# A change to a kernel

A Trainium2 kernel in raw Bass. Each change is traced through the code before it is run; then its result is given, and at the end why.

## The inputs

From the reference program:

~~~python
kernel_name = 'mk_adj_seq_d1_adj_r2_39fcec'
_drawn_inputs = setup_inputs
def setup_inputs(seed: int=0):
    np.random.seed(seed)
    _w = jnp.asarray
    def _rec_inputs():
        import jax
        import jax.numpy as jnp
        _gk = jax.random.key(seed)
        x = 0.0003765 + 1 * jax.random.normal(jax.random.fold_in(_gk, 1), (64, 128, 256), jnp.float32)
        _w = (1.0 + jnp.arange(128, dtype=jnp.float32)) ** (-0.5)
        _w = _w / _w.mean()
        _pij = jnp.clip(0.0625 * _w[:, None] * _w[None, :], 0.0, 1.0)
        _a = jax.random.uniform(jax.random.fold_in(_gk, 2), (64, 128, 128)) < _pij
        adj = _a.astype(jnp.int32)
        return (x, adj)
    x, adj = _rec_inputs()
    def _L0_gnn_setup():
        import jax, jax.numpy as jnp
        import numpy as np
        B, N, H, D = (8, 512, 256, 4)
        EPS = 1e-08
        LN_EPS = 1e-05
        def _linear(x, W, b):
            return x @ W.T + b
        key = jax.random.key(seed)
        ks = jax.random.split(key, 20)
        inp = {'adj': jax.random.randint(ks[0], (B, N, N), 0, D + 1, dtype=jnp.int32), 'relative_pos': jax.random.randint(ks[1], (B, N, N), 0, 16, dtype=jnp.int32), 'hid': jax.random.normal(ks[2], (B, N, H), dtype=jnp.float32), 'Wd': jax.random.normal(ks[3], (H, D * H), dtype=jnp.float32) * (1.0 / np.sqrt(D * H)), 'bd': jnp.zeros((H,), jnp.float32)}
        s = 1.0 / np.sqrt(H)
        for i, nm in enumerate(['ri', 'rh', 'zi', 'zh', 'ni', 'nh']):
            inp['W' + nm] = jax.random.normal(ks[4 + i], (H, H), dtype=jnp.float32) * s
            inp['b' + nm] = jnp.zeros((H,), jnp.float32)
        inp['gamma'] = jnp.ones((H,), jnp.float32)
        inp['beta'] = jnp.zeros((H,), jnp.float32)
        return inp
    _L0_gnn_all = _L0_gnn_setup()
    _L0_gnn_in = {k: v for k, v in _L0_gnn_all.items() if k in ('Wd', 'bd', 'Wri', 'bri', 'Wrh', 'brh', 'Wzi', 'bzi', 'Wzh', 'bzh', 'Wni', 'bni', 'Wnh', 'bnh', 'gamma', 'beta')}
    del _L0_gnn_all
    return {'x': x, 'adj': adj, 'L0_gnn_Wd': _L0_gnn_in['Wd'], 'L0_gnn_bd': _L0_gnn_in['bd'], 'L0_gnn_Wri': _L0_gnn_in['Wri'], 'L0_gnn_bri': _L0_gnn_in['bri'], 'L0_gnn_Wrh': _L0_gnn_in['Wrh'], 'L0_gnn_brh': _L0_gnn_in['brh'], 'L0_gnn_Wzi': _L0_gnn_in['Wzi'], 'L0_gnn_bzi': _L0_gnn_in['bzi'], 'L0_gnn_Wzh': _L0_gnn_in['Wzh'], 'L0_gnn_bzh': _L0_gnn_in['bzh'], 'L0_gnn_Wni': _L0_gnn_in['Wni'], 'L0_gnn_bni': _L0_gnn_in['bni'], 'L0_gnn_Wnh': _L0_gnn_in['Wnh'], 'L0_gnn_bnh': _L0_gnn_in['bnh'], 'L0_gnn_gamma': _L0_gnn_in['gamma'], 'L0_gnn_beta': _L0_gnn_in['beta']}
def setup_inputs(seed=0):
    import zlib
    import numpy as np
    out = dict(_drawn_inputs(seed))
    spreads = {'L0_gnn_bd': (0.0, 0.1),
     'L0_gnn_bri': (0.0, 0.66),
     'L0_gnn_brh': (0.0, 0.615),
     'L0_gnn_bzi': (0.0, 0.1),
     'L0_gnn_bzh': (0.0, 0.1),
     'L0_gnn_bni': (0.0, 0.1),
     'L0_gnn_bnh': (0.0, 0.1),
     'L0_gnn_gamma': (1.0, 0.2),
     'L0_gnn_beta': (0.0, 0.1)}
    factors = {'L0_gnn_Wri': 2.797}
    for name, (base, spread) in spreads.items():
        noise = np.random.default_rng([zlib.crc32(name.encode()), seed]).standard_normal(out[name].shape)
        drawn = base * np.exp(spread * noise) if base else spread * noise
        out[name] = jnp.asarray(drawn.astype(out[name].dtype))
    for name, factor in factors.items():
        out[name] = (out[name] * factor).astype(out[name].dtype)
    return out
~~~

## The kernel

This version passes the check below. Parts that the changes do not touch are left out, as marked.

~~~python
import concourse.bass as bass
from concourse import mybir
from contextlib import ExitStack
GRAPHS, N, H, D = 64, 128, 256, 4
EPS, LN_EPS = 1e-8, 1e-5
HC = H // 128
PAIRS = GRAPHS // 2
LAG_GATES = 2
LAG_MIX = LAG_GATES + 1
LAG_NORM = LAG_MIX + 1
STEPS = PAIRS + LAG_NORM
XRING = 4
BODY = XRING
FIRST = 6
ROUNDS = 6
LAST = FIRST + ROUNDS * BODY
GATE = 3 * 128
A21, A22, A11, A12, S1, S3, S2, S4 = range(8)
# ... lines 19 to 24 stand in the diff
    ctx = ExitStack()
    with ctx:
        def sb(name, shape, dt=f32):
            return ctx.enter_context(nc.sbuf_tensor(name, shape, dt))
        def bank(name):
            return ctx.enter_context(nc.psum_tensor(name, [128, 512], f32))
        def sem(name):
            return ctx.enter_context(nc.semaphore(name))
        wd_hi = sb("wd_hi", [128, HC, D * H], f32r)
        wd_lo = sb("wd_lo", [128, HC, D * H], f32r)
        wx_hi = sb("wx_hi", [128, WBLOCKS, GATE], f32r)
        wx_lo = sb("wx_lo", [128, WBLOCKS, GATE], f32r)
        wo_hi = sb("wo_hi", [128, WBLOCKS, GATE], f32r)
        wo_lo = sb("wo_lo", [128, WBLOCKS, GATE], f32r)
# ... lines 39 to 41 left out
        bd_rows = sb("bd_rows", [128, H])
        vec_rows = sb("vec_rows", [128, 4 * H])
        gamma_rows, beta_rows = slice(2 * H, 3 * H), slice(3 * H, 4 * H)
# ... lines 45 to 48 left out
        x_f = sb("x_f", [128, 2, 8, N])
        x_hi = sb("x_hi", [128, XRING, 8, N], f32r)
        x_lo = sb("x_lo", [128, XRING, 8, N], f32r)
        adj_in = sb("adj_in", [128, 2, 2 * N], i32)
        x_rows = sb("x_rows", [128, 2, 2, H])
        masks = sb("masks", [128, 2, 2, D, N], f32r)
        y_hi = sb("y_hi", [128, 2, D * H], f32r)
        y_lo = sb("y_lo", [128, 2, D * H], f32r)
        counts = sb("counts", [128, 2, 2, D])
        rcount = sb("rcount", [128, 2, 2, D])
        ratio = sb("ratio", [128, 2, 2, 2])
        out_rows = sb("out_rows", [128, 2, H])
        o_sums = sb("o_sums", [128, 5, N])
        o_hi = sb("o_hi", [128, 2, 7, N], f32r)
        o_lo = sb("o_lo", [128, 2, 7, N], f32r)
        stats = sb("stats", [128, 2, 6])
        mean_var = sb("mean_var", [128, 2, 2])
        var_eps = sb("var_eps", [128, 2])
        rstd = sb("rstd", [128, 2])
        shared = sb("shared", [128, 8 * H + 2 * 8 * GATE])
        wd_f = shared[:, 0:8 * H].rearrange("p (c f) -> p c f", c=HC)
        wx_f = shared[:, 8 * H:8 * H + 8 * GATE].rearrange("p (b f) -> p b f", b=8)
        wo_f = shared[:, 8 * H + 8 * GATE:8 * H + 16 * GATE].rearrange("p (b f) -> p b f", b=8)
        def later(at, parts):
            return shared[:, at:at + parts * 512]
# ... lines 74 to 80 stand in the diff
        z_part = later(5632, 1)
        u3_sb = later(7168, 1)
        normed = later(6144, 2).rearrange("p (k g f) -> p k g f", k=2, g=2)
        more_vec = x_rows[:, :, :, :].rearrange("p k g f -> p (k g f)")
        y_bank = [bank("y_bank0"), bank("y_bank1")]
        p_bank = bank("p_bank")
        alpha = bank("alpha")
        beta = bank("beta")
        gamma = bank("gamma")
        t_bank = bank("t_bank")
        mix = bank("mix")
        x_loaded = [sem("x_loaded0"), sem("x_loaded1")]
        adj0_loaded = sem("adj0_loaded")
        adj_loaded = [sem("adj_loaded0"), sem("adj_loaded1")]
        rows_loaded = [sem("rows_loaded0"), sem("rows_loaded1")]
        wd_loaded = [sem(f"wd_loaded{t}") for t in range(2 * HC)]
        wx_loaded = sem("wx_loaded")
        wo_loaded = sem("wo_loaded")
# ... lines 99 to 104 left out
        banks_marked = sem("banks_marked")
        wd_hi_ready = sem("wd_hi_ready")
        wd_ready = sem("wd_ready")
        wx_sum = sem("wx_sum")
        wo_sum = sem("wo_sum")
# ... lines 110 to 125 stand in the diff
        rcount_ready = sem("rcount_ready")
        ratio_ready = sem("ratio_ready")
        y_done = [sem("y0_done"), sem("y1_done")]
        yhi_ready = [sem("yhi0_ready"), sem("yhi1_ready")]
        ylo_ready = [sem("ylo0_ready"), sem("ylo1_ready")]
        p_first = sem("p_first")
        p_scaled = sem("p_scaled")
        p_done = sem("p_done")
        half_ready = sem("half_ready")
# ... lines 135 to 151 left out
        p3_done = sem("p3_done")
# ... lines 153 to 160 left out
        pre_ready = sem("pre_ready")
# ... lines 162 to 166 left out
        mv_ready = sem("mv_ready")
        ve_ready = sem("ve_ready")
        rstd_ready = sem("rstd_ready")
        scaled_ready = sem("scaled_ready")
        result_ready = sem("result_ready")
# ... lines 172 to 179 left out
        def has_pair(k):
            return 0 <= k < PAIRS
        def half(b):
            return slice(b * 512, (b + 1) * 512)
        def split_lo(dst, full, hi):
            return dst, full, hi.bitcast(f32), ALU.subtract
        def label_masks(k, d):
            src = adj_in[:, k % 2, :].rearrange("p (g m) -> p g m", g=2)
            return masks[:, k % 2, :, d, :], src, float(d + 1), None, ALU.is_equal
# ... lines 189 to 192 left out
        def _(sp):
            def load_x(k, index):
                sp.dma_start(x_f[:, k % 2, 0:4, :], xT[index].rearrange("p (b n) -> p b n", b=4))\
                    .then_inc(x_loaded[k % 2], 16)
            def load_adj(k, index):
                sp.dma_start(adj_in[:, k % 2, :], adjT[index]).then_inc(adj_loaded[k % 2], 16)
            load_x(0, 0)
            load_wd(sp, 0, 0)
            load_wd(sp, 1, 0)
            load_wd(sp, 1, 1)
            sp.dma_start(bd_rows[:, :], bd.partition_broadcast(128)).then_inc(bd_loaded, 16)
            load_x(1, 1)
            for part, dst, signal in ((0, wx_f, wx_loaded), (1, wo_f, wo_loaded)):
                src = wgT[part].rearrange("p (b f) -> p b f", b=4)
                sp.dma_start(dst[:, 0:PLAIN, :], src[:, 0:PLAIN, :]).then_inc(signal, 16)
                sp.dma_start(dst[:, B12, :], src[:, PLAIN, :]).then_inc(signal, 16)
            load_adj(1, 1)
            sp.dma_start(vec_rows[:, :], vectors[0:4 * H].partition_broadcast(128)).then_inc(vec_loaded, 16)
# ... lines 211 to 217 stand in the diff
                k = i - LAG_GATES
                if has_pair(k):
                    if k == 0:
                        sp.wait_ge(bias_ready, 1)
                    if k >= 2:
                        sp.wait_ge(from_ready, up(k - 1))
                    sp.dma_start(x_rows[:, k % 2, :, :], x[up(k)].rearrange("p (g f) -> p g f", g=2))\
                        .then_inc(rows_loaded[k % 2], 16)
                j = i - LAG_NORM
                if has_pair(j):
                    sp.wait_ge(result_ready, up(2 * j + 2, 2))
                    sp.dma_start(out[up(j)].rearrange("p (g f) -> p g f", g=2), normed[:, j % 2, :, :])\
                        .then_inc(stored[j % 2], 16)
            run_steps(sp, step)
            for slot in range(2):
                sp.wait_ge(stored[slot], 16 * PAIRS // 2)
        @block.tensor
        def _(pe):
# ... lines 236 to 245 left out
            def step(i, up):
                q = i - LAG_GATES
                def y(g, b):
                    if not has_pair(i):
                        return
                    if b == 0 and g == 0:
                        if i == 0:
                            pe.wait_ge(xlo0_ready, 1)
                        else:
                            pe.wait_ge(xlo_ready, up(i))
                    if 2 * i + g >= 1:
                        pe.wait_ge(ylo_ready[b], up(2 * i + g, 2))
                    for c in range(HC):
# ... lines 259 to 261 left out
                        done = three_passes(y_bank[b][:, :], x_hi[:, i % XRING, blk, :], x_lo[:, i % XRING, blk, :],
# ... lines 263 to 265 left out
                def count(k):
                    pe.wait_ge(masks_ready, up(D * (k + 1), D))
                    if k >= 2:
                        pe.wait_ge(olo_ready, up(k - 1))
                    elif k == 1:
                        pe.wait_ge(counts_ready, 1)
                    for g in range(2):
                        halves = masks[:, k % 2, g, :, :].bitcast(bf16).rearrange("n d (m t) -> n d m t", t=2)
                        for d in range(D):
                            last = nc.tensor.matmul(t_bank[:, g * D + d:g * D + d + 1], halves[:, d, :, 1],
                                                    ones_bf[:, :], start=True, stop=True)
                    last.then_inc(count_done, 1)
                def p_part(k, g, second):
                    at = 2 * k + g
                    if second:
                        pe.wait_ge(p_scaled, up(2 * at + 2, 4))
                    else:
                        pe.wait_ge(ylo_ready[0], up(at + 1, 2))
                        pe.wait_ge(ylo_ready[1], up(at + 1, 2))
                        if at >= 1:
                            pe.wait_ge(out_ready, up(at, 2))
                    for b in range(2):
                        d = 2 * b + second
                        for part in (y_hi, y_lo):
                            first = not second and b == 0 and part is y_hi
                            last = nc.tensor.matmul(p_bank[:, b * H:(b + 1) * H], masks[:, k % 2, g, d, :],
                                                    part[:, g, d * H:(d + 1) * H], start=first,
                                                    stop=(part is y_lo),
                                                    skip_group_check=second or b == 1)
# ... lines 295 to 306 stand in the diff
                        pe.wait_ge(oslo_ready, up(q + 1))
                    return three_passes(dst[:, 128:512], o_hi[:, q % 2, left - 1, :], o_lo[:, q % 2, left - 1, :],
# ... lines 309 to 322 stand in the diff
                if has_pair(i - 1):
                    pe.wait_ge(out_ready, up(2 * i, 2))
                    if i < PAIRS:
                        pe.wait_ge(counts_ready, up(i + 1))
                    for g in range(2):
                        for c in range(HC):
                            last = nc.tensor.transpose(t_bank[:, (2 * g + c) * N:(2 * g + c + 1) * N],
                                                       out_rows[:, g, c * N:(c + 1) * N], ident[:, :])
                    last.then_inc(t_done, 1)
                if has_pair(q):
                    pe.wait_ge(beta_seeded, up(q + 1))
                    product(alpha, S2, T2).then_inc(p6_done, 1)
                    product(beta, A12, B21).then_inc(p2_done, 1)
# ... lines 336 to 340 left out
                if has_pair(q):
                    pe.wait_ge(u2_ready, up(q + 1))
                    product(alpha, S3, T3).then_inc(p7_done, 1)
# ... lines 344 to 346 left out
                if has_pair(q):
                    pe.wait_ge(u3_ready, up(q + 1))
                    product(alpha, A22, T4).then_inc(p4_done, 1)
                    pe.wait_ge(c22_ready, up(q + 1))
                    product(gamma, S4, B22).then_inc(p3_done, 1)
                if has_pair(i):
                    p_part(i, 1, False)
                if has_pair(i + 1):
                    count(i + 1)
# ... lines 356 to 377 stand in the diff
                        nc.scalar.activation(y_hi[:, g, half(b)], y_bank[b][:, :], ACT.Copy)\
                            .then_inc(yhi_ready[b], 1)
                def scale(k, g):
                    act.wait_ge(p_first, up(2 * k + g + 1, 2))
                    act.wait_ge(ratio_ready, up(k + 1))
                    for b in range(2):
                        nc.scalar.activation(p_bank[:, b * H:(b + 1) * H], p_bank[:, b * H:(b + 1) * H], ACT.Copy,
                                             scale=ratio[:, k % 2, g, b:b + 1]).then_inc(p_scaled, 1)
                if has_pair(i - 1):
                    scale(i - 1, 1)
                if has_pair(q):
                    if q >= 1:
                        act.wait_ge(c12_ready, up(q))
                    else:
                        act.wait_ge(bias_ready, 1)
                        act.wait_ge(banks_marked, 1)
# ... lines 394 to 401 stand in the diff
                        act.wait_ge(c11_ready, up(q))
                    nc.scalar.activation(beta[:, :], alpha[:, :], ACT.Copy).then_inc(beta_seeded, 1)
                if has_pair(m):
                    act.wait_ge(c11_ready, up(m + 1))
                    act.wait_ge(c21_ready, up(m + 1))
                    act.wait_ge(c22_ready, up(m + 1))
                    act.wait_ge(c12_ready, up(m + 1))
                    if m >= 1:
                        act.wait_ge(zpart_ready, up(m))
# ... lines 411 to 417 stand in the diff
                    if m >= 1:
# ... lines 419 to 426 stand in the diff
                        act.wait_ge(p3_done, up(i - 2))
                    nc.scalar.activation(o_hi[:, (i - 1) % 2, 0:3, :],
                                         t_bank[:, N:4 * N].rearrange("p (b n) -> p b n", b=3), ACT.Relu)\
                        .then_inc(ohi_ready, 1)
                    if i >= 2:
                        act.wait_ge(osum_ready, up(4 * (i - 1), 4))
                    nc.scalar.activation(o_sums[:, A21, :], t_bank[:, 0:N], ACT.Relu).then_inc(relu_ready, 1)
                    nc.scalar.activation(t_bank[:, N:4 * N], t_bank[:, N:4 * N], ACT.Relu).then_inc(relu_ready, 1)
                if has_pair(q):
# ... lines 436 to 438 left out
                    nc.scalar.activation(u2_sb[:, :], alpha[:, :], ACT.Copy).then_inc(u2_ready, 1)
                    act.wait_ge(p2_done, up(q + 1))
                    if q >= 1:
                        act.wait_ge(pre_ready, up(q))
                        act.wait_ge(rz_ready, up(q))
                    nc.scalar.activation(c_sb[:, 1, 0, :], beta[:, :], ACT.Copy).then_inc(c11_ready, 1)
                if has_pair(i):
                    scale(i, 0)
                y_high(1, 0)
                if has_pair(q):
                    act.wait_ge(p7_done, up(q + 1))
# ... lines 450 to 475 stand in the diff
                        act.wait_ge(pre_ready, up(q))
                        act.wait_ge(rz_ready, up(q))
                    nc.scalar.activation(c_sb[:, 0, 0, :], alpha[:, :], ACT.Copy).then_inc(c21_ready, 1)
                if has_pair(i - 1):
# ... lines 480 to 484 left out
                    nc.scalar.activation(alpha[:, :], vec_rows[:, 0:512], ACT.Copy).then_inc(alpha_loaded, 1)
            run_steps(act, step)
        @block.vector
        def _(dve):
            dve.wait_ge(xhi_ready, 1)
            nc.vector.tensor_tensor(*split_lo(x_lo[:, 0, 0:4, :], x_f[:, 0, 0:4, :], x_hi[:, 0, 0:4, :]))\
                .then_inc(xlo0_ready, 1)
            for b in range(2):
                for c in range(HC):
                    dve.wait_ge(wd_hi_ready, b * HC + c + 1)
                    nc.vector.tensor_tensor(*split_lo(wd_lo[:, c, half(b)], wd_f[:, c, half(b)],
                                                      wd_hi[:, c, half(b)])).then_inc(wd_ready, 1)
            dve.wait_ge(adj0_loaded, 16)
            for d in range(D):
                nc.vector.tensor_scalar(*label_masks(0, d)).then_inc(masks_ready, 1)
            def step(i, up):
                q, m, j = i - LAG_GATES, i - LAG_MIX, i - LAG_NORM
                def y_low(g, b):
                    if has_pair(i):
                        dve.wait_ge(yhi_ready[b], up(2 * i + g + 1, 2))
                        nc.vector.tensor_tensor(*split_lo(y_lo[:, g, half(b)], y_bank[b][:, :], y_hi[:, g, half(b)]))\
                            .then_inc(ylo_ready[b], 1)
                def sum_labels(k, g):
                    dve.wait_ge(p_done, up(2 * k + g + 1, 2))
                    if k >= 1:
                        dve.wait_ge(t_done, up(k))
                    nc.vector.scalar_tensor_tensor(out_rows[:, g, :], p_bank[:, 0:H], rcount[:, k % 2, g, 1:2],
                                                   bd_rows[:, :], ALU.mult, ALU.add).then_inc(half_ready, 1)
# ... lines 513 to 530 stand in the diff
                        dve.wait_ge(mv_ready, up(2 * m, 2))
                    nc.vector.bn_stats(stats[:, g, :], mix[:, g * H:(g + 1) * H]).then_inc(stats_ready[g], 1)
                def norm_sums(g):
# ... lines 534 to 545 stand in the diff
                    for g in range(2):
                        dve.wait_ge(scaled_ready, up(2 * j + g + 1, 2))
                        nc.vector.scalar_tensor_tensor(normed[:, j % 2, g, :], mix[:, g * H:(g + 1) * H],
                                                       rstd[:, g:g + 1], vec_rows[:, beta_rows],
                                                       ALU.mult, ALU.add).then_inc(result_ready, 1)
# ... lines 551 to 566 stand in the diff
                    dve.wait_ge(rn_ready, up(m + 1))
# ... lines 568 to 582 stand in the diff
                    if i >= 2:
                        dve.wait_ge(oslo_ready, up(i - 1))
                    nc.vector.tensor_tensor(o_sums[:, S1 - 3, :], o_sums[:, A21, :], blocks[:, A22, :], ALU.add)\
                        .then_inc(osum_ready, 1)
                    nc.vector.tensor_tensor(o_sums[:, S3 - 3, :], o_sums[:, A21, :], blocks[:, A11, :], ALU.subtract)\
                        .then_inc(osum_ready, 1)
                    dve.wait_ge(osum_ready, up(4 * i - 2, 4))
                    nc.vector.tensor_tensor(o_sums[:, S2 - 3, :], o_sums[:, S1 - 3, :], blocks[:, A11, :],
                                            ALU.subtract).then_inc(osum_ready, 1)
                    dve.wait_ge(ohi_ready, up(i))
                    nc.vector.tensor_tensor(*split_lo(o_lo[:, (i - 1) % 2, 0:3, :], blocks[:, 1:4, :],
                                                      o_hi[:, (i - 1) % 2, 0:3, :])).then_inc(olo_ready, 1)
# ... lines 595 to 612 stand in the diff
                    if q >= 1:
                        dve.wait_ge(pre_ready, up(q))
                        dve.wait_ge(rz_ready, up(q))
                    nc.vector.tensor_tensor(c_sb[:, 0, 1, :], gamma[:, :], u3_sb[:, :], ALU.add).then_inc(c22_ready, 1)
# ... lines 617 to 625 left out
                if i == 0:
                    dve.wait_ge(wx_loaded, 32)
                    nc.vector.tensor_tensor(wx_f[:, T1, :], wx_f[:, B12, :], wx_f[:, B11, :], ALU.subtract)\
                        .then_inc(wx_sum, 1)
                    nc.vector.tensor_tensor(wx_f[:, T3, :], wx_f[:, B12, :], wx_f[:, B22, :], ALU.subtract)\
                        .then_inc(wx_sum, 1)
                    dve.wait_ge(wx_sum, 2)
                    nc.vector.tensor_tensor(wx_f[:, T2, :], wx_f[:, B22, :], wx_f[:, T1, :], ALU.subtract)\
                        .then_inc(wx_sum, 1)
# ... lines 635 to 640 stand in the diff
                        .then_inc(bias_part, 1)
                    nc.vector.tensor_tensor(more_vec[:, 128:GATE], more_vec[:, 128:GATE], more_vec[:, 768:1024],
                                            ALU.add).then_inc(bias_part, 1)
# ... lines 644 to 652 stand in the diff
                    if q >= 1:
# ... lines 654 to 661 stand in the diff
            nc.gpsimd.memset(zeros_bf[:, :], 0.0).then_inc(zeros_ready, 1)
            nc.gpsimd.memset(power[:, :], -0.5).then_inc(ident_zero, 1)
            nc.gpsimd.memset(ident[:, :], 0.0).then_inc(ident_zero, 1)
            load_wd(pool, 0, 1)
            pool.dma_start(adj_in[:, 0, :], adjT[0]).then_inc(adj0_loaded, 16)
            nc.gpsimd.memset(ones_bf[:, :], 1.0)
            nc.gpsimd.memset(ln_eps[:, :], LN_EPS)
# ... lines 669 to 699 stand in the diff
                    if m >= 1:
                        pool.wait_ge(zpart_ready, up(m))
                    nc.gpsimd.tensor_tensor(from_n[:, :], x_rows[:, m % 2, :, :].rearrange("p g f -> p (g f)"), n_sb[:, :],
                                            ALU.subtract).then_inc(from_ready, 1)
                    pool.wait_ge(from_ready, up(m + 1))
                    if m >= 1:
                        pool.wait_ge(mix_ready, up(m))
# ... lines 707 to 718 stand in the diff
                        .then_inc(wo_sum, 1)
                    nc.gpsimd.tensor_tensor(wo_f[:, T3, :], wo_f[:, B12, :], wo_f[:, B22, :], ALU.subtract)\
                        .then_inc(wo_sum, 1)
                    pool.wait_ge(wo_sum, 2)
                    nc.gpsimd.tensor_tensor(wo_f[:, T2, :], wo_f[:, B22, :], wo_f[:, T1, :], ALU.subtract)\
                        .then_inc(wo_sum, 1)
# ... lines 725 to 741 stand in the diff
                        .then_inc(ve_ready, 1)
                    if m >= 1:
                        pool.wait_ge(result_ready, up(2 * m, 2))
                    pool.wait_ge(ve_ready, up(m + 1))
                    nc.gpsimd.tensor_tensor(rstd[:, :], var_eps[:, :], power[:, :], ALU.pow).then_inc(rstd_ready, 1)
            run_steps(pool, step)
def kernel(x, adj, L0_gnn_Wd, L0_gnn_bd, L0_gnn_Wri, L0_gnn_bri, L0_gnn_Wrh, L0_gnn_brh, L0_gnn_Wzi, L0_gnn_bzi,
# ... lines 749 to 760 left out
    xT = np.asarray(x).reshape(PAIRS, 2, N, HC, 128).transpose(0, 4, 1, 3, 2).reshape(PAIRS, 128, 2 * HC * N)
    adjT = np.asarray(adj).reshape(PAIRS, 2, N, N).transpose(0, 3, 1, 2).reshape(PAIRS, N, 2 * N)
    rows = np.asarray(x).reshape(PAIRS, 2, N, H).transpose(0, 2, 1, 3).reshape(PAIRS, N, 2 * H)
    wd = np.asarray(L0_gnn_Wd).reshape(H, D, H).transpose(1, 0, 2).reshape(D * H, H)
# ... lines 765 to 779 left out
    args.append(nc.dram_tensor("out", (PAIRS, N, 2 * H), mybir.dt.float32, kind="ExternalOutput").ap())
    gnn_kernel(nc, *args)
    res = run_bass_kernel_spmd(nc, [{f"in_{n}": a for n, a in arrays.items()}], core_ids=[0])
    return res.results[0]["out"].reshape(PAIRS, N, 2, H).transpose(0, 2, 1, 3).reshape(GRAPHS, N, H)
~~~

## The check

Each version is built for the chip and then run in the instruction-level simulator with its race detector on. The run must end, and the outputs must be finite and agree with the reference within bounds. A version can fail by a data race, a semaphore race, a deadlock, NaN or inf, wrong values, a read of memory that it has not written, or a refusal by the build. The simulator fills memory that was never written with NaN and refuses most reads of bytes that still belong to an earlier tile.

## Change 1, to the kernel above

~~~diff
--- before.py
+++ after.py
@@ -19,6 +19,7 @@
 B11, B21, B22, T1, T2, T3, T4, B12 = range(8)
 WBLOCKS = 7
 PLAIN = 3
+ASKED = (B11, T1, T2, B21, T3, T4, B22)
 def gnn_kernel(nc, x, xT, adjT, wdT, wgT, bd, vectors, out):
     f32, f32r, bf16, i32 = mybir.dt.float32, mybir.dt.float32r, mybir.dt.bfloat16, mybir.dt.int32
     ALU, ACT = mybir.AluOpType, mybir.ActivationFunctionType
@@ -74,7 +75,6 @@
         c_sb = later(0, 4).rearrange("p (g j f) -> p g j f", g=2, j=2)
         rz_sb = later(2048, 2).rearrange("p (g j f) -> p g j f", g=2, j=2)
         u2_sb = later(3072, 1)
-        rn_sb = later(3584, 1)
         pre_n = later(4096, 1)
         n_sb = later(4608, 1)
         from_n = later(5120, 1)
@@ -110,16 +110,15 @@
         wx_hi_ready = sem("wx_hi_ready")
         wo_hi_ready = sem("wo_hi_ready")
         wx_ready = sem("wx_ready")
-        wo_plain_ready = sem("wo_plain_ready")
-        wo_sums_ready = sem("wo_sums_ready")
+        wo_ready = sem("wo_ready")
         bias_part = sem("bias_part")
         bias_ready = sem("bias_ready")
         xhi_ready = sem("xhi_ready")
         xlo0_ready = sem("xlo0_ready")
         xlo_ready = sem("xlo_ready")
         xsum_ready = sem("xsum_ready")
-        xshi_ready = sem("xshi_ready")
-        xslo_ready = sem("xslo_ready")
+        xshi0_ready = sem("xshi0_ready")
+        xslo0_ready = sem("xslo0_ready")
         masks_ready = sem("masks_ready")
         count_done = sem("count_done")
         counts_ready = sem("counts_ready")
@@ -211,7 +210,10 @@
             sp.dma_start(more_vec[:, :], vectors[4 * H:8 * H].partition_broadcast(128)).then_inc(vec_loaded, 16)
             def step(i, up):
                 if has_pair(i + 2):
-                    sp.wait_ge(xsum_ready, up(3 * i + 3, 3))
+                    if i == 0:
+                        sp.wait_ge(xslo0_ready, 1)
+                    else:
+                        sp.wait_ge(xlo_ready, up(i))
                     load_x(i, up(i + 2))
                     sp.wait_ge(masks_ready, up(D * (i + 1), D))
                     load_adj(i, up(i + 2))
@@ -295,12 +297,12 @@
                     last.then_inc(p_done if second else p_first, 1)
                 def product(dst, left, w):
                     slot = q % XRING
+                    if q == 0:
+                        pe.wait_ge(wx_ready, ASKED.index(w) + 1)
                     three_passes(dst[:, 0:GATE], x_hi[:, slot, left, :], x_lo[:, slot, left, :],
                                  wx_hi[:, w, :], wx_lo[:, w, :])
-                    if q == 0 and w <= B22:
-                        pe.wait_ge(wo_plain_ready, 1)
-                    elif q == 0:
-                        pe.wait_ge(wo_sums_ready, w - B22)
+                    if q == 0:
+                        pe.wait_ge(wo_ready, ASKED.index(w) + 1)
                     if w <= B22 and left != S4:
                         pe.wait_ge(olo_ready, up(q + 1))
                     else:
@@ -309,14 +311,13 @@
                                         wo_hi[:, w, :], wo_lo[:, w, :])
                 y(0, 0)
                 if has_pair(q):
-                    if q == 0:
-                        pe.wait_ge(wx_ready, 2)
                     pe.wait_ge(alpha_loaded, up(q + 1))
                     product(alpha, A11, B11).then_inc(p1_done, 1)
                 if has_pair(i - 1):
                     p_part(i - 1, 1, True)
                 if has_pair(q):
-                    pe.wait_ge(xslo_ready, up(q + 1))
+                    if q == 0:
+                        pe.wait_ge(xslo0_ready, 1)
                     pe.wait_ge(gamma_loaded, up(q + 1))
                     product(gamma, S1, T1).then_inc(p5_done, 1)
                 y(0, 1)
@@ -356,22 +357,31 @@
             run_steps(pe, step)
         @block.scalar
         def _(act):
-            def split_plain(k, slot_free, loaded):
-                act.wait_ge(x_loaded[k % 2], loaded)
-                if slot_free is not None:
-                    act.wait_ge(p3_done, slot_free)
-                nc.scalar.activation(x_hi[:, k % XRING, 0:4, :], x_f[:, k % 2, 0:4, :], ACT.Copy)\
-                    .then_inc(xhi_ready, 1)
             act.wait_ge(ident_zero, 1)
             nc.scalar.activation(warm[:, :], power[:, 0:1], ACT.Sigmoid)
-            split_plain(0, None, 16)
+            act.wait_ge(x_loaded[0], 16)
+            nc.scalar.activation(x_hi[:, 0, 0:4, :], x_f[:, 0, 0:4, :], ACT.Copy).then_inc(xhi_ready, 1)
             for b in range(2):
                 for c in range(HC):
                     act.wait_ge(wd_loaded[b * HC + c], 16)
                     nc.scalar.activation(wd_hi[:, c, half(b)], wd_f[:, c, half(b)], ACT.Copy)\
                         .then_inc(wd_hi_ready, 1)
+            act.wait_ge(xsum_ready, 3)
+            nc.scalar.activation(x_hi[:, 0, 4:8, :], x_f[:, 0, 4:8, :], ACT.Copy).then_inc(xshi0_ready, 1)
             def step(i, up):
                 q, m = i - LAG_GATES, i - LAG_MIX
+                def weights_x(w):
+                    if w <= B22:
+                        act.wait_ge(wx_loaded, 32)
+                    else:
+                        act.wait_ge(wx_sum, 4)
+                    nc.scalar.activation(wx_hi[:, w, :], wx_f[:, w, :], ACT.Copy).then_inc(wx_hi_ready, 1)
+                def weights_o(w):
+                    if w <= B22:
+                        act.wait_ge(wo_loaded, 32)
+                    else:
+                        act.wait_ge(wo_sum, 4)
+                    nc.scalar.activation(wo_hi[:, w, :], wo_f[:, w, :], ACT.Copy).then_inc(wo_hi_ready, 1)
                 def y_high(g, b):
                     if has_pair(i):
                         act.wait_ge(y_done[b], up(2 * i + g + 1, 2))
@@ -394,8 +404,11 @@
                     nc.scalar.activation(gamma[:, :], bias_step[:, :], ACT.Copy).then_inc(gamma_loaded, 1)
                 y_high(0, 0)
                 if i == 1:
-                    act.wait_ge(wx_sum, 4)
-                    nc.scalar.activation(wx_hi[:, T1:B12, :], wx_f[:, T1:B12, :], ACT.Copy).then_inc(wx_hi_ready, 1)
+                    weights_x(T2)
+                    weights_o(B11)
+                if i == 2:
+                    weights_x(B22)
+                    weights_o(T3)
                 if has_pair(q):
                     act.wait_ge(p1_done, up(q + 1))
                     if q >= 1:
@@ -411,7 +424,11 @@
                         act.wait_ge(rn_ready, up(m))
                     nc.scalar.activation(rz_sb[:, :, :, :], c_sb[:, :, :, 128:GATE], ACT.Sigmoid).then_inc(rz_ready, 1)
                 if has_pair(i + 1):
-                    split_plain(i + 1, up(i - 2) if i >= 3 else None, up(16 * ((i + 1) // 2 + 1), 8))
+                    k = i + 1
+                    act.wait_ge(xsum_ready, up(3 * k + 3, 3))
+                    if k >= XRING:
+                        act.wait_ge(p3_done, up(i - 2))
+                    nc.scalar.activation(x_hi[:, k % XRING, :, :], x_f[:, k % 2, :, :], ACT.Copy).then_inc(xhi_ready, 1)
                 y_high(0, 1)
                 if has_pair(m):
                     act.wait_ge(pre_ready, up(m + 1))
@@ -419,8 +436,10 @@
                         act.wait_ge(mix_ready, up(m))
                     nc.scalar.activation(n_sb[:, :], pre_n[:, :], ACT.Tanh).then_inc(tanh_ready, 1)
                 if i == 1:
-                    act.wait_ge(wo_loaded, 32)
-                    nc.scalar.activation(wo_hi[:, 0:PLAIN, :], wo_f[:, 0:PLAIN, :], ACT.Copy).then_inc(wo_hi_ready, 1)
+                    weights_o(T1)
+                    weights_x(B21)
+                if i == 2:
+                    weights_o(T4)
                 if has_pair(i - 1):
                     act.wait_ge(t_done, up(i))
                     if i >= 4:
@@ -450,26 +469,25 @@
                     if q >= 1:
                         act.wait_ge(c22_ready, up(q))
                     nc.scalar.activation(u3_sb[:, :], alpha[:, :], ACT.Copy).then_inc(u3_ready, 1)
-                if i == 1:
-                    act.wait_ge(wo_sum, 4)
-                    nc.scalar.activation(wo_hi[:, T1:B12, :], wo_f[:, T1:B12, :], ACT.Copy).then_inc(wo_hi_ready, 1)
+                if i == 0:
+                    weights_x(B11)
+                if i == 1:
+                    weights_x(T3)
+                    weights_o(T2)
+                if i == 2:
+                    weights_o(B22)
                 if has_pair(i - 1):
                     act.wait_ge(osum_ready, up(4 * i, 4))
                     if i >= 4:
                         act.wait_ge(p3_done, up(i - 2))
                     nc.scalar.activation(o_hi[:, (i - 1) % 2, 3:7, :], o_sums[:, 1:5, :], ACT.Copy)\
                         .then_inc(oshi_ready, 1)
-                for k in (0, 1) if i == 0 else (i + 1,):
-                    if has_pair(k):
-                        act.wait_ge(xsum_ready, up(3 * k + 3, 3))
-                        if k >= XRING:
-                            act.wait_ge(p3_done, up(i - 2))
-                        nc.scalar.activation(x_hi[:, k % XRING, 4:8, :], x_f[:, k % 2, 4:8, :], ACT.Copy)\
-                            .then_inc(xshi_ready, 1)
                 y_high(1, 1)
                 if i == 0:
-                    act.wait_ge(wx_loaded, 32)
-                    nc.scalar.activation(wx_hi[:, 0:PLAIN, :], wx_f[:, 0:PLAIN, :], ACT.Copy).then_inc(wx_hi_ready, 1)
+                    weights_x(T1)
+                if i == 1:
+                    weights_o(B21)
+                    weights_x(T4)
                 if has_pair(q):
                     act.wait_ge(p4_done, up(q + 1))
                     if q >= 1:
@@ -513,18 +531,21 @@
                     dve.wait_ge(half_ready, up(2 * k + g + 1, 2))
                     nc.vector.scalar_tensor_tensor(out_rows[:, g, :], p_bank[:, H:2 * H], rcount[:, k % 2, g, 3:4],
                                                    out_rows[:, g, :], ALU.mult, ALU.add).then_inc(out_ready, 1)
-                def invert_counts(k):
+                def count_add(k):
                     dve.wait_ge(count_done, up(k + 1))
                     if k >= 2:
+                        dve.wait_ge(half_ready, up(2 * k - 2, 2))
+                    nc.vector.tensor_scalar(counts[:, k % 2, :, :], t_bank[:, 0:2 * D].rearrange("p (g d) -> p g d", g=2),
+                                            EPS, None, ALU.add).then_inc(counts_ready, 1)
+                def count_invert(k):
+                    dve.wait_ge(counts_ready, up(k + 1))
+                    if k >= 2:
                         dve.wait_ge(out_ready, up(2 * k - 2, 2))
-                    at = counts[:, k % 2, :, :]
-                    nc.vector.tensor_scalar(at, t_bank[:, 0:2 * D].rearrange("p (g d) -> p g d", g=2), EPS, None,
-                                            ALU.add).then_inc(counts_ready, 1)
-                    dve.wait_ge(counts_ready, up(k + 1))
-                    nc.vector.reciprocal(rcount[:, k % 2, :, :], at).then_inc(rcount_ready, 1)
+                    nc.vector.reciprocal(rcount[:, k % 2, :, :], counts[:, k % 2, :, :]).then_inc(rcount_ready, 1)
+                def count_ratio(k):
                     dve.wait_ge(rcount_ready, up(k + 1))
-                    nc.vector.tensor_tensor(ratio[:, k % 2, :, :], rcount[:, k % 2, :, 0:4:2], at[:, :, 1:4:2],
-                                            ALU.mult).then_inc(ratio_ready, 1)
+                    nc.vector.tensor_tensor(ratio[:, k % 2, :, :], rcount[:, k % 2, :, 0:4:2],
+                                            counts[:, k % 2, :, 1:4:2], ALU.mult).then_inc(ratio_ready, 1)
                 def norm_stats(g):
                     dve.wait_ge(mix_ready, up(m + 1))
                     if m >= 1:
@@ -534,12 +555,31 @@
                     dve.wait_ge(vec_loaded, 32)
                     dve.wait_ge(stats_ready[g], up(m + 1))
                     nc.vector.bn_aggr(mean_var[:, g, :], stats[:, g, :]).then_inc(mv_ready, 1)
+                def weights_x(w):
+                    dve.wait_ge(wx_hi_ready, ASKED.index(w) + 1)
+                    nc.vector.tensor_tensor(*split_lo(wx_lo[:, w, :], wx_f[:, w, :], wx_hi[:, w, :])).then_inc(wx_ready, 1)
+                def make_masks():
+                    dve.wait_ge(adj_loaded[(i + 1) % 2], up(16 * ((i + 2) // 2), 8))
+                    if i >= 1:
+                        dve.wait_ge(p_done, up(2 * i, 2))
+                    for d in range(D):
+                        nc.vector.tensor_scalar(*label_masks(i + 1, d)).then_inc(masks_ready, 1)
+                def norm_centre(g):
+                    dve.wait_ge(mv_ready, up(2 * j + 2, 2))
+                    nc.vector.scalar_tensor_tensor(mix[:, g * H:(g + 1) * H], mix[:, g * H:(g + 1) * H],
+                                                   mean_var[:, g, 0:1], vec_rows[:, gamma_rows],
+                                                   ALU.subtract, ALU.mult).then_inc(scaled_ready, 1)
+                if has_pair(i):
+                    count_add(i)
                 if has_pair(j):
-                    dve.wait_ge(mv_ready, up(2 * j + 2, 2))
-                    for g in range(2):
-                        nc.vector.scalar_tensor_tensor(mix[:, g * H:(g + 1) * H], mix[:, g * H:(g + 1) * H],
-                                                       mean_var[:, g, 0:1], vec_rows[:, gamma_rows],
-                                                       ALU.subtract, ALU.mult).then_inc(scaled_ready, 1)
+                    norm_centre(0)
+                if has_pair(i):
+                    count_invert(i)
+                if has_pair(j):
+                    norm_centre(1)
+                if has_pair(i):
+                    count_ratio(i)
+                if has_pair(j):
                     dve.wait_ge(rstd_ready, up(j + 1))
                     if j >= 2:
                         dve.wait_ge(stored[j % 2], up(16 * (j // 2), 8))
@@ -551,16 +591,20 @@
                 y_low(0, 0)
                 if i == 1:
                     dve.wait_ge(bd_loaded, 16)
-                    dve.wait_ge(wx_hi_ready, 1)
-                    nc.vector.tensor_tensor(*split_lo(wx_lo[:, 0:PLAIN, :], wx_f[:, 0:PLAIN, :], wx_hi[:, 0:PLAIN, :]))\
-                        .then_inc(wx_ready, 1)
+                if has_pair(i + 1) and i >= 2:
+                    make_masks()
                 if has_pair(i - 1):
                     sum_labels(i - 1, 1)
+                if i == 1:
+                    weights_x(T1)
+                if i == 2:
+                    weights_x(T3)
                 if has_pair(m):
                     dve.wait_ge(rz_ready, up(m + 1))
                     if m >= 1:
                         dve.wait_ge(pre_ready, up(m))
-                    nc.vector.tensor_tensor(rn_sb[:, :].rearrange("p (g j f) -> p g j f", g=2, j=2),
+                        dve.wait_ge(result_ready, up(2 * m, 2))
+                    nc.vector.tensor_tensor(mix[:, :].rearrange("p (g j f) -> p g j f", g=2, j=2),
                                             c_sb[:, :, :, 0:128],
                                             rz_sb[:, :, 0, :].rearrange("p g (j f) -> p g j f", j=2), ALU.mult)\
                         .then_inc(rn_ready, 1)
@@ -568,15 +612,13 @@
                     if m >= 1:
                         dve.wait_ge(tanh_ready, up(m))
                     nc.vector.tensor_tensor(pre_n[:, :].rearrange("p (g j f) -> p g j f", g=2, j=2),
-                                            rn_sb[:, :].rearrange("p (g j f) -> p g j f", g=2, j=2),
+                                            mix[:, :].rearrange("p (g j f) -> p g j f", g=2, j=2),
                                             c_sb[:, :, :, GATE:512], ALU.add).then_inc(pre_ready, 1)
                 y_low(0, 1)
-                if i == 0:
-                    invert_counts(0)
-                if i == 1:
-                    dve.wait_ge(wx_hi_ready, 2)
-                    nc.vector.tensor_tensor(*split_lo(wx_lo[:, T1:B12, :], wx_f[:, T1:B12, :], wx_hi[:, T1:B12, :]))\
-                        .then_inc(wx_ready, 1)
+                if i == 1:
+                    weights_x(T2)
+                if i == 2:
+                    weights_x(T4)
                 if has_pair(i - 1):
                     blocks = t_bank[:, :].rearrange("p (b n) -> p b n", b=4)
                     dve.wait_ge(relu_ready, up(2 * i, 2))
@@ -595,18 +637,17 @@
                     dve.wait_ge(osum_ready, up(4 * i - 1, 4))
                     nc.vector.tensor_tensor(o_sums[:, S4 - 3, :], blocks[:, A12, :], o_sums[:, S2 - 3, :],
                                             ALU.subtract).then_inc(osum_ready, 1)
-                if has_pair(i + 1):
-                    dve.wait_ge(adj_loaded[(i + 1) % 2], up(16 * ((i + 2) // 2), 8))
-                    if i >= 1:
-                        dve.wait_ge(p_done, up(2 * i, 2))
-                    for d in range(D):
-                        nc.vector.tensor_scalar(*label_masks(i + 1, d)).then_inc(masks_ready, 1)
                 if has_pair(m):
                     dve.wait_ge(zpart_ready, up(m + 1))
-                    if m >= 1:
-                        dve.wait_ge(result_ready, up(2 * m, 2))
+                    dve.wait_ge(pre_ready, up(m + 1))
                     nc.vector.tensor_tensor(mix[:, :], z_part[:, :], n_sb[:, :], ALU.add).then_inc(mix_ready, 1)
                 y_low(1, 0)
+                if i < 2:
+                    make_masks()
+                if i == 1:
+                    weights_x(B21)
+                if i == 2:
+                    weights_x(B22)
                 if has_pair(q):
                     dve.wait_ge(p5_done, up(q + 1))
                     dve.wait_ge(u3_ready, up(q + 1))
@@ -635,6 +676,7 @@
                     dve.wait_ge(wx_sum, 3)
                     nc.vector.tensor_tensor(wx_f[:, T4, :], wx_f[:, B21, :], wx_f[:, T2, :], ALU.subtract)\
                         .then_inc(wx_sum, 1)
+                    weights_x(B11)
                 if i == 1:
                     dve.wait_ge(vec_loaded, 32)
                     nc.vector.tensor_tensor(vec_rows[:, 128:GATE], vec_rows[:, 128:GATE], more_vec[:, 512:768], ALU.add)\
@@ -644,9 +686,6 @@
                     dve.wait_ge(bias_part, 2)
                     nc.vector.tensor_tensor(bias_step[:, :], more_vec[:, 0:512], vec_rows[:, 0:512], ALU.subtract)\
                         .then_inc(bias_ready, 1)
-                    dve.wait_ge(wo_hi_ready, 1)
-                    nc.vector.tensor_tensor(*split_lo(wo_lo[:, 0:PLAIN, :], wo_f[:, 0:PLAIN, :], wo_hi[:, 0:PLAIN, :]))\
-                        .then_inc(wo_plain_ready, 1)
                 if has_pair(q):
                     dve.wait_ge(p3_done, up(q + 1))
                     dve.wait_ge(u2_ready, up(q + 1))
@@ -654,8 +693,6 @@
                         dve.wait_ge(pre_ready, up(q))
                         dve.wait_ge(rz_ready, up(q))
                     nc.vector.tensor_tensor(c_sb[:, 1, 1, :], gamma[:, :], u2_sb[:, :], ALU.add).then_inc(c12_ready, 1)
-                if has_pair(i + 1):
-                    invert_counts(i + 1)
             run_steps(dve, step)
         @block.gpsimd
         def _(pool):
@@ -669,31 +706,38 @@
             pool.wait_ge(ident_zero, 2)
             nc.gpsimd.affine_select(out=ident[:, :], in_=ident[:, :], compare_op=ALU.not_equal, fill=1.0,
                                     base=0, pattern=[[-1, 128]], channel_multiplier=1).then_inc(const_ready, 1)
+            def sum_blocks(k, up, loaded):
+                a = x_f[:, k % 2, :, :]
+                pool.wait_ge(x_loaded[k % 2], loaded)
+                if k == 2:
+                    pool.wait_ge(xslo0_ready, 1)
+                elif k >= 2:
+                    pool.wait_ge(xlo_ready, up(k - 2))
+                nc.gpsimd.tensor_tensor(a[:, S1, :], a[:, A21, :], a[:, A22, :], ALU.add).then_inc(xsum_ready, 1)
+                pool.wait_ge(xsum_ready, up(3 * k + 1, 3))
+                nc.gpsimd.tensor_tensor(a[:, S3:S2 + 1, :], a[:, A21:S1 + 1:4, :],
+                                        a[:, A11, :].unsqueeze(1).broadcast_to([128, 2, N]), ALU.subtract)\
+                    .then_inc(xsum_ready, 1)
+                pool.wait_ge(xsum_ready, up(3 * k + 2, 3))
+                nc.gpsimd.tensor_tensor(a[:, S4, :], a[:, A12, :], a[:, S2, :], ALU.subtract).then_inc(xsum_ready, 1)
+            sum_blocks(0, lambda n, k=1: n, 16)
+            pool.wait_ge(xshi0_ready, 1)
+            nc.gpsimd.tensor_tensor(*split_lo(x_lo[:, 0, 4:8, :], x_f[:, 0, 4:8, :], x_hi[:, 0, 4:8, :]))\
+                .then_inc(xslo0_ready, 1)
             def step(i, up):
                 q, m = i - LAG_GATES, i - LAG_MIX
-                def sum_blocks(k):
-                    a = x_f[:, k % 2, :, :]
-                    if k == 0:
-                        pool.wait_ge(xlo0_ready, 1)
-                    else:
-                        pool.wait_ge(xlo_ready, up(k))
-                    if k >= 2:
-                        pool.wait_ge(xslo_ready, up(k - 1))
-                    nc.gpsimd.tensor_tensor(a[:, S1, :], a[:, A21, :], a[:, A22, :], ALU.add).then_inc(xsum_ready, 1)
-                    pool.wait_ge(xsum_ready, up(3 * k + 1, 3))
-                    nc.gpsimd.tensor_tensor(a[:, S3:S2 + 1, :], a[:, A21:S1 + 1:4, :],
-                                            a[:, A11, :].unsqueeze(1).broadcast_to([128, 2, N]), ALU.subtract)\
-                        .then_inc(xsum_ready, 1)
-                    pool.wait_ge(xsum_ready, up(3 * k + 2, 3))
-                    nc.gpsimd.tensor_tensor(a[:, S4, :], a[:, A12, :], a[:, S2, :], ALU.subtract).then_inc(xsum_ready, 1)
-                def split_sums(k):
-                    pool.wait_ge(xshi_ready, up(k + 1))
-                    nc.gpsimd.tensor_tensor(*split_lo(x_lo[:, k % XRING, 4:8, :], x_f[:, k % 2, 4:8, :],
-                                                      x_hi[:, k % XRING, 4:8, :])).then_inc(xslo_ready, 1)
+                def weights_o(w):
+                    pool.wait_ge(wo_hi_ready, ASKED.index(w) + 1)
+                    nc.gpsimd.tensor_tensor(*split_lo(wo_lo[:, w, :], wo_f[:, w, :], wo_hi[:, w, :])).then_inc(wo_ready, 1)
                 if has_pair(i + 1):
-                    pool.wait_ge(xhi_ready, up(i + 2))
-                    nc.gpsimd.tensor_tensor(*split_lo(x_lo[:, (i + 1) % XRING, 0:4, :], x_f[:, (i + 1) % 2, 0:4, :],
-                                                      x_hi[:, (i + 1) % XRING, 0:4, :])).then_inc(xlo_ready, 1)
+                    k = i + 1
+                    sum_blocks(k, up, up(16 * (k // 2 + 1), 8))
+                    pool.wait_ge(xhi_ready, up(k + 1))
+                    nc.gpsimd.tensor_tensor(*split_lo(x_lo[:, k % XRING, :, :], x_f[:, k % 2, :, :],
+                                                      x_hi[:, k % XRING, :, :])).then_inc(xlo_ready, 1)
+                if i == 1:
+                    for w in (B11, T1, T2):
+                        weights_o(w)
                 if has_pair(m):
                     pool.wait_ge(tanh_ready, up(m + 1))
                     pool.wait_ge(rows_loaded[m % 2], up(16 * (m // 2 + 1), 8))
@@ -707,12 +751,6 @@
                     nc.gpsimd.tensor_tensor(z_part[:, :].rearrange("p (g f) -> p g f", g=2), rz_sb[:, :, 1, :],
                                             from_n[:, :].rearrange("p (g f) -> p g f", g=2), ALU.mult)\
                         .then_inc(zpart_ready, 1)
-                for k in (0, 1) if i == 0 else (i + 1,):
-                    if has_pair(k):
-                        sum_blocks(k)
-                for k in (0, 1) if i == 0 else (i + 1,):
-                    if has_pair(k):
-                        split_sums(k)
                 if i == 0:
                     pool.wait_ge(wo_loaded, 32)
                     nc.gpsimd.tensor_tensor(wo_f[:, T1, :], wo_f[:, B12, :], wo_f[:, B11, :], ALU.subtract)\
@@ -725,17 +763,15 @@
                     pool.wait_ge(wo_sum, 3)
                     nc.gpsimd.tensor_tensor(wo_f[:, T4, :], wo_f[:, B21, :], wo_f[:, T2, :], ALU.subtract)\
                         .then_inc(wo_sum, 1)
-                if i == 1:
-                    pool.wait_ge(wo_hi_ready, 2)
-                    for w in (T1, T2, T3, T4):
-                        nc.gpsimd.tensor_tensor(*split_lo(wo_lo[:, w, :], wo_f[:, w, :], wo_hi[:, w, :]))\
-                            .then_inc(wo_sums_ready, 1)
                 if has_pair(i - 1):
                     pool.wait_ge(oshi_ready, up(i))
                     if i >= 4:
                         pool.wait_ge(p3_done, up(i - 2))
                     nc.gpsimd.tensor_tensor(*split_lo(o_lo[:, (i - 1) % 2, 3:7, :], o_sums[:, 1:5, :],
                                                       o_hi[:, (i - 1) % 2, 3:7, :])).then_inc(oslo_ready, 1)
+                if i == 2:
+                    for w in (B21, T3, T4, B22):
+                        weights_o(w)
                 if has_pair(m):
                     pool.wait_ge(mv_ready, up(2 * m + 2, 2))
                     nc.gpsimd.tensor_tensor(var_eps[:, :], mean_var[:, :, 1], ln_eps[:, :], ALU.add)\
~~~

### Trace

1. Hunks in order.
- `ASKED` orders the weight blocks.
- `rn_sb` (shared 3584) goes, and `rn` moves into `mix`.
- `wo_plain_ready`/`wo_sums_ready` become `wo_ready`. `xshi0_ready`/`xslo0_ready` replace `xshi_ready`/`xslo_ready`.
- SP gates x reloads on `xslo0_ready` or `xlo_ready`.
- PE `product` waits on `wx_ready` and `wo_ready` per block at q == 0. Its S1 wait becomes `xslo0_ready`.
- ACT splits weights one block at a time over steps 0 to 2. x_hi is written as eight blocks at once, from k = 1 on.
- DVE count work is divided and moved to the step's start, masks move, and `weights_x` is spread over steps 0 to 2.
- Pool sums x before the split, and `weights_o` runs at i == 1 (three blocks) and i == 2 (four blocks, after the `oslo_ready` block).

2. Are the counting semaphores met in `ASKED` order (B11, T1, T2, B21, T3, T4, B22)?
- ACT `weights_x`: step 0 B11, T1; step 1 T2, B21, T3, T4; step 2 B22.
- ACT `weights_o`: step 1 B11, T1, T2, B21; step 2 T3, T4, B22.
- DVE `weights_x`: step 0 B11; step 1 T1, T2, B21; step 2 T3, T4, B22.
- Pool `weights_o`: step 1 B11, T1, T2; step 2 B21, T3, T4, B22.
All four match, so count n always names the same block. The names agree; the placement is a separate matter.

3. x path. Prologue: Pool `sum_blocks(0)` waits `x_loaded[0]` at 16 and gives `xsum_ready` 3. ACT splits blocks 4:8 (`xshi0_ready`), and Pool writes x_lo 4:8 (`xslo0_ready`). At step 0, k = 1: `x_loaded[1]` 16, xsum 6, ACT x_hi, `xhi_ready` 2, Pool x_lo, `xlo_ready` 1. SP reloads x_f slot 0 at i = 0 after `xslo0_ready`. DVE's reader of x_f slot 0 signals `xlo0_ready`, which SP does not wait on, so is that read covered? ACT waits `wd_hi_ready` on nobody, and Pool's `xslo0_ready` does not follow DVE's `split_lo(x_lo[:, 0, 0:4, :]...)`. ACT's `xshi0_ready` needs nothing from DVE. SP's later-issued `load_x(0, 2)` therefore has no printed wait that covers DVE's read of x_f 0:4. `load_adj` waits masks, but only after `load_x`. This is a possible unordered pair on the x_f slot 0 blocks. It is held for weighing: DVE starts the read as soon as `xhi_ready` reaches 1, long before ACT gets through the wd loads.

4. Counts. `count_add(0)` now stands before DVE's `y_low(0, 0)` and needs `count_done` 1. PE's `count(0)` is in lines left out. If it precedes PE's first wait on `ylo_ready`, no cycle forms. Those lines cannot be judged.

5. PE at step 2 (q = 0). The visible sequence is B11, T1, T2, then `product(beta, A12, B21)`. `up` is plain before FIRST = 6. For B11, T1 and T2 the `wo_ready` waits are 1, 2, 3. Pool supplies them in step 1 after ACT's `weights_o(T2)`, which follows ACT's `t_done` 1. That needs `out_ready` 2 and `counts_ready` 2 from DVE and nothing more from Pool beyond `wo_sum` 4 (its step 0). Step 1 can proceed.

6. For B21 the PE wait is `pe.wait_ge(wo_ready, ASKED.index(w) + 1)`, that is 4. The only incrementer of `wo_ready` is Pool's `weights_o`, and the fourth increment is the first of `for w in (B21, T3, T4, B22)` at i == 2. What stands in front of it on Pool? Step 2 gives `sum_blocks(3)`, the x_lo split, then `if has_pair(i - 1): pool.wait_ge(oshi_ready, up(i))`, which waits for 2, and only afterwards the B21 block. has_pair(1) is true, so the wait is real.

7. Who raises `oshi_ready` to 2? ACT raises it once per step with has_pair(i - 1): step 1 gives 1, step 2 gives 2. ACT's step 2 order is: `weights_x(B22)`, `weights_o(T3)`, beta seed after p1, x_hi for k = 3, `weights_o(T4)`, relus, u2_sb, then `act.wait_ge(p2_done, up(q + 1))`, c11, `scale`, `y_high(1, 0)`, `act.wait_ge(p7_done, up(q + 1))`, u3_sb, `weights_o(B22)`, and only then the o_hi 3:7 activation with `.then_inc(oshi_ready, 1)`.

8. `p2_done` 1 comes from `product(beta, A12, B21).then_inc(p2_done, 1)`, which is the product standing at `wo_ready` 4. The chain is: Pool waits `oshi_ready` 2; ACT, in front of that increment, waits `p2_done` 1; PE, in front of that increment, waits `wo_ready` 4; Pool would give it only after its own wait. Each engine issues its stream in order; the Trainium skill's PSUM page gives ACT and GpSimd strict FIFO queues and has matmuls start and complete in program order. The cycle is closed on every schedule.

9. Can another party break it? DVE touches neither `wo_ready` nor `oshi_ready`. The step 1 Pool loop covers only (B11, T1, T2), so `wo_ready` stops at 3. Before the change the wo splits were finished in step 1 on DVE and Pool, ahead of any such wait. The cycle stands.

10. Lifetimes in `shared`. wx_f B22 is 2816..3200 and u2_sb is 3072..3584. DVE reads B22 after `y_low(1, 0)`, whose `yhi_ready` 6 follows ACT's u2 write, so its low half would be wrong. wo_f T4 is 7424..7808 and u3_sb is 7168..7680. ACT writes u3 after `p7_done`, which covers only `wo_ready` 5, so Pool's T4 read is unordered. Both lie beyond the point where the engines stop: u2 may be written, but the DVE read of B22 and the u3 write are never reached.

11. Remaining places. `rn` in `mix` at m = 0 happens in step 3, with `result_ready` guarding m >= 1, and the final `mix` write waits `pre_ready`. The operands are SBUF or PSUM on DVE and legal. All of this is after step 2.

12. Weighing. The certain event is the three-engine cycle in step 2 of Pool, ACT and PE. The x_f reload of step 3 is earlier but only possible as a report, since its missing cover depends on how the left-out load and wait lines act. The `shared` overlaps come later than the stop. The forecast is that the run stops with Pool on `oshi_ready`, ACT on `p2_done` and PE on `wo_ready`.

Verdict before the run: it deadlocks (chance of passing: 2 in 100).

### Result

The version failed with a data race.

~~~text
RaceCondition: Single-core race (core 0)
WRITE(x_f) without proper synchronization with prior op READ(x_f) which is DVE instruction #1, but this WRITE is only synchronized with DVE instructions through #0. The current op is SDMA packets on HWDGE queue of SP (qSPDynamicHW) engines 0,1,2,3,4,5,6,7,8,9,10,11,12,13,14,15 (#13 on engine 0).
Prior Instruction I-2632 : DVE TensorTensor wait:S[xhi_ready]>=1 out=[dt.float32r@x_lo_set:[[4096, 128], [1, 512]]] in=[dt.float32@x_f_set:[[2048, 128], [1, 512]], dt.float32@x_hi_set:[[4096, 128], [1, 512]]] op=AluOpType.subtract  update:S[xlo0_ready]++1
Current Instruction I-66 :  SP DMACopy wait:S[xslo0_ready]>=1 out=[dt.float32@x_f_set:[[2048, 128], [1, 512]]] in=[dt.float32@in_xT_set+131072:[[512, 128], [1, 512]]] queue=qSPDynamicHW mode=Copy oob_is_err=True cce_op=AluOpType.bypass single_packet=False ant_dge_precooked=True  update:S[x_loaded0]+=16
~~~

## Trying a fix

Step 3 found it: DVE #1 reads `x_f`, SP's `xslo0_ready` wait reaches only DVE #0. The reload must also wait for `xlo0_ready`. Steps 6 to 8 and 10 name the hidden cycle and overlaps: Pool's splits move earlier, `u2_sb` shifts to T1/T2, `u3_sb` waits for T4.

~~~diff
--- before.py
+++ after.py
@@ -75,5 +75,5 @@
         c_sb = later(0, 4).rearrange("p (g j f) -> p g j f", g=2, j=2)
         rz_sb = later(2048, 2).rearrange("p (g j f) -> p g j f", g=2, j=2)
-        u2_sb = later(3072, 1)
+        u2_sb = later(3200, 1)
         pre_n = later(4096, 1)
         n_sb = later(4608, 1)
@@ -212,4 +212,5 @@
                 if has_pair(i + 2):
                     if i == 0:
+                        sp.wait_ge(xlo0_ready, 1)
                         sp.wait_ge(xslo0_ready, 1)
                     else:
@@ -469,4 +470,6 @@
                     if q >= 1:
                         act.wait_ge(c22_ready, up(q))
+                    if q == 0:
+                        act.wait_ge(wo_ready, ASKED.index(T4) + 1)
                     nc.scalar.activation(u3_sb[:, :], alpha[:, :], ACT.Copy).then_inc(u3_ready, 1)
                 if i == 0:
@@ -739,4 +742,7 @@
                     for w in (B11, T1, T2):
                         weights_o(w)
+                if i == 2:
+                    for w in (B21, T3, T4, B22):
+                        weights_o(w)
                 if has_pair(m):
                     pool.wait_ge(tanh_ready, up(m + 1))
@@ -770,7 +776,4 @@
                     nc.gpsimd.tensor_tensor(*split_lo(o_lo[:, (i - 1) % 2, 3:7, :], o_sums[:, 1:5, :],
                                                       o_hi[:, (i - 1) % 2, 3:7, :])).then_inc(oslo_ready, 1)
-                if i == 2:
-                    for w in (B21, T3, T4, B22):
-                        weights_o(w)
                 if has_pair(m):
                     pool.wait_ge(mv_ready, up(2 * m + 2, 2))
~~~

SP now follows every reader of `x_f` slot 0. Pool reaches `wo_ready` 4 to 6 from ACT increments that precede ACT's waits on `p2_done` and `p7_done`, so the cycle opens. `u2_sb` at 3200 to 3712 lies in T1 and T2, both read by `wx_ready` 3. The new ACT wait for 6 adds no cycle. The remaining risk is the left-out place of `count(0)`, likely before `y(1, 0)`, and another hidden overlap; a pass is likely. Chance of passing: 82 in 100.

The patched version passed the check.

The pass confirms that the patched version is free of the reported race; it was not run on a chip. The added `xlo0_ready` wait cures the fault. The moved Pool loop, the new `u2_sb` address and the wait before `u3_sb` were never tested alone. At q == 0 ACT's `u3_sb` copy gives up its overlap with Pool's T4 split. The place of `count(0)` and the wait before the `u2_sb` copy are guesses at left-out lines.

## Why change 1 failed

Before the change, SP waited for `xsum_ready` 3, and Pool's old `sum_blocks(0)` began with `pool.wait_ge(xlo0_ready, 1)`, so that count implied DVE's read. The check's message applies the rule: a write must be ordered after an earlier read of the same bytes, and between an engine and another engine's DMA queue that order has to come through semaphores, directly or through other engines.

The Trainium skill's overview calls unsynchronised concurrent access a real hazard. Nothing enforces the gap here, but damage on a chip is uncertain (not run).

The trace in hindsight. Step 3 found the very pair and the missing cover. Step 12 then ranked it "only possible as a report, since its missing cover depends on how the left-out load and wait lines act". That was the error. Both `load_x` and SP's waits are printed, and DVE's read signals only `xlo0_ready`, which neither SP nor the new `sum_blocks(0)` waits for. The reload is issued in SP's step 0, before the stop in step 2. Step 3's remark that DVE starts "long before" weighed time where the checker weighs order.

The cycle of steps 6 to 9 recounts correctly. It is a second fault that no run reached, and the patched version lacks it. Step 5 was wrong that nothing more than `wo_sum` 4 is needed from Pool: in step 1 ACT also waits for `xsum_ready` 9 before it reaches `weights_o(T2)`. Pool's `sum_blocks(2)` supplies it ahead of Pool's own `weights_o` loop, so the conclusion that step 1 can proceed stands.

Step 10's overlaps also recount. In the patched version `u2_sb` at 3200..3712 no longer touches B22. `u3_sb` still shares addresses with T4, but its first write now waits for `wo_ready` 6, which follows Pool's read of T4.

To carry over. When a change moves or drops a wait on one engine, list every other engine whose later wait relied on it transitively, and check that each reader of a reloaded buffer still reaches the reload. A missing path at an early step outranks a certain deadlock at a later one, however wide the time gap looks.
